# A change to a kernel

A Trainium2 kernel in Tile for eight cores. Each change is traced through the code before it is run; then its result is given, and at the end why.

## The inputs

From the reference program:

~~~python
kernel_name = 'mk_xattn_ffn_d1_seqx_r4_2a7713'
~~~

The reference program's inputs, by name, type and shape, before any split over the cores:

~~~text
x: bfloat16 [2, 1024, 256]
ctx_1024: bfloat16 [2, 64, 256]
L0_xattn_W1: bfloat16 [256, 256]
L0_xattn_b1: bfloat16 [256]
L0_xattn_W2: bfloat16 [256, 256]
L0_xattn_b2: bfloat16 [256]
L0_xattn_gamma: bfloat16 [256]
L0_xattn_beta: bfloat16 [256]
L0_ffn_Wr: bfloat16 [8, 256]
L0_ffn_W1: bfloat16 [8, 1024, 256]
L0_ffn_W2: bfloat16 [8, 256, 512]
~~~

## The kernel

This version passes the check below.

~~~python
from contextlib import ExitStack
from concourse import mybir
from concourse.libnrt import PhysicalAddress, logical_to_physical_core_id
from concourse.kernels.custom_comms.operand import get_peer_info
BF = mybir.dt.bfloat16
F32 = mybir.dt.float32
U32 = mybir.dt.uint32
ACT = mybir.ActivationFunctionType
ALU = mybir.AluOpType
ET = mybir.EngineType
GROUP = [list(range(8))]
NCH = 4
CAP = 128
LIMIT = CAP
def input_shard_spec():
    return {
        "x": (None, ("core_a", "core_b", "hbm"), None),
        "L0_ffn_W1": (("core_a", "core_b", "hbm"), None, None),
        "L0_ffn_W2": (("core_a", "core_b", "hbm"), None, None),
    }
def kernel(tc, ins, outs):
    nc = tc.nc
    V, S, G, T = nc.vector, nc.scalar, nc.gpsimd, nc.tensor
    out = outs[0]
    TT = range(2)
    with ExitStack() as es:
        pool = es.enter_context(tc.sbuf_pool(name="sb", bufs=1))
        wk = es.enter_context(tc.sbuf_pool(name="wk", bufs=2))
        hk = es.enter_context(tc.sbuf_pool(name="hk", bufs=4))
        pp = es.enter_context(tc.psum_pool(name="pp", bufs=8))
        es.enter_context(tc.manual_schedule(engines={ET.PE, ET.DVE, ET.Activation, ET.Pool, ET.SP}))
        def ps(shape, dt=F32):
            return pp.tile(shape, dt, name="ps")
        w1n = pool.tile([128, 8, 256], BF, name="w1n")
        w2n = pool.tile([128, 2, 512], BF, name="w2n")
        x_sb = pool.tile([128, 2, 256], BF, name="x_sb")
        ctx_sb = pool.tile([128, 256], BF, name="ctx_sb")
        w1x = pool.tile([128, 2, 256], BF, name="w1x")
        w2x = pool.tile([128, 2, 256], BF, name="w2x")
        rows = [pool.tile([1, 256], BF, name=f"row{i}") for i in range(4)]
        gb = [pool.tile([128, 256], BF, name=f"gb{i}") for i in range(2)]
        wr_sb = pool.tile([8, 256], BF, name="wr_sb")
        ld = nc.sync.dma_start
        ld(out=x_sb[:], in_=ins["x"].rearrange("t p c -> p t c"))
        nc.scalar.dma_start(out=ctx_sb[:], in_=ins["ctx_1024"].rearrange("b u c -> (b u) c"))
        ld(out=w1n[:], in_=ins["L0_ffn_W1"][0].rearrange("(t p) c -> p t c", p=128))
        ld(out=w2n[:], in_=ins["L0_ffn_W2"][0].rearrange("(t p) f -> p t f", p=128))
        for i, k in enumerate(("gamma", "beta", "b1")):
            ld(out=rows[i][:], in_=ins["L0_xattn_" + k][None, :])
        ld(out=w1x[:], in_=ins["L0_xattn_W1"].rearrange("(t p) c -> p t c", p=128))
        ld(out=rows[3][:], in_=ins["L0_xattn_b2"][None, :])
        ld(out=w2x[:], in_=ins["L0_xattn_W2"].rearrange("(t p) c -> p t c", p=128))
        ones_b = pool.tile([128, 128], BF, name="ones_b")
        V.memset(ones_b[:], 1.0)
        cst = pool.tile([128, 3], F32, name="cst")
        for i, v in enumerate((1.0, -0.5, 0.5)):
            V.memset(cst[:, i:i + 1], v)
        ones_f = pool.tile([128, 128], F32, name="ones_f")
        V.memset(ones_f[:], 1.0)
        warm = pool.tile([128, 1], F32, name="warm")
        S.activation(out=warm[:], in_=cst[:, 0:1], func=ACT.Exp)
        ident = pool.tile([128, 128], BF, name="ident")
        G.affine_select(out=ident[:], in_=ones_b[:], pattern=[[-1, 128]], compare_op=ALU.is_equal, fill=0.0, base=0, channel_multiplier=1)
        tri = pool.tile([128, 128], BF, name="tri")
        G.affine_select(out=tri[:], in_=ones_b[:], pattern=[[1, 128]], compare_op=ALU.is_gt, fill=0.0, base=0, channel_multiplier=-1)
        cum = [pool.tile([128, 128], BF, name=f"cum{t}") for t in TT]
        V.scalar_tensor_tensor(out=cum[0][:], in0=ident[:], scalar=-128.0, in1=tri[:], op0=ALU.mult, op1=ALU.add)
        V.scalar_tensor_tensor(out=cum[1][:], in0=ident[:], scalar=128.0, in1=tri[:], op0=ALU.mult, op1=ALU.subtract)
        G.dma_start(out=wr_sb[:], in_=ins["L0_ffn_Wr"][:, :])
        for i, k in enumerate(("gamma", "beta")):
            G.dma_start(out=gb[i][:], in_=ins["L0_xattn_" + k][None, :].broadcast_to([128, 256]))
        ident_f = pool.tile([128, 128], F32, name="ident_f")
        G.affine_select(out=ident_f[:], in_=ones_f[:], pattern=[[-1, 128]], compare_op=ALU.is_equal, fill=0.0, base=0, channel_multiplier=1)
        iota8 = pool.tile([128, 8], F32, name="iota8")
        G.iota(iota8[:], pattern=[[1, 8]], base=0, channel_multiplier=0, allow_small_or_imprecise_dtypes=True)
        iot = [pool.tile([128, 128], BF, name=f"iot{t}") for t in TT]
        G.iota(iot[0][:], pattern=[[1, 128]], base=-128, channel_multiplier=0, allow_small_or_imprecise_dtypes=True)
        G.iota(iot[1][:], pattern=[[1, 128]], base=1, channel_multiplier=0, allow_small_or_imprecise_dtypes=True)
        D = [dict() for _ in TT]
        def wt(t, key, shape, dt=F32):
            D[t][key] = wk.tile(shape, dt, name=key)
            return D[t][key]
        def bn(t, src, key):
            st = wt(t, key + "st", [128, 6])
            V.bn_stats(out=st[:], in_=src)
        def agg(t, key):
            mv = wt(t, key + "mv", [128, 2])
            V.bn_aggr(out=mv[:], in_=D[t][key + "st"][:])
        def rstd(t, eps, key, dt=F32, power=1):
            ve = wt(t, key + "ve", [128, 1])
            V.tensor_scalar(out=ve[:], in0=D[t][key + "mv"][:, 1:2], scalar1=eps, scalar2=None, op0=ALU.add)
            rs = wt(t, key + "rs", [128, 1], dt)
            G.tensor_tensor(out=rs[:], in0=ve[:], in1=cst[:, power:power + 1], op=ALU.pow)
        def aggr(t, eps, key, *k):
            agg(t, key)
            rstd(t, eps, key, *k)
        mine = [pool.tile([128, 768], BF, name=f"mine{j}") for j in range(NCH)]
        every = [pool.tile([128, 8, 768], BF, name=f"every{j}") for j in range(NCH)]
        own = {}
        cc_es = ExitStack()
        cc1 = cc_es.enter_context(tc.collective(replica_groups=GROUP, shared_outs=[e[:] for e in every], sems=NCH))
        def own_t(j, part):
            if part == 0:
                own[j] = ps([128, 768], BF)
                for ct in range(2):
                    for vg in range(2):
                        o = (ct * 2 + vg) * 128
                        T.transpose(own[j][:, o:o + 128], w1n[:, vg * 4 + j, ct * 128:(ct + 1) * 128], ident[:])
            else:
                for ct in range(2):
                    T.transpose(own[j][:, 512 + ct * 128:512 + (ct + 1) * 128], w2n[:, ct, j * 128:(j + 1) * 128], ident[:])
        def own_send(j):
            cc1.remote_dma_broadcast_einops(every[j][:], mine[j][:], remote_sem=cc1.sems[j], repeat="R p f -> S p R f")
        dm = ps([128, 128])
        def spin(n):
            for _ in range(n):
                T.matmul(dm[:], lhsT=ones_b[:], rhs=ones_b[:], start=True, stop=True)
        x1 = [pool.tile([128, 256], F32, name=f"x1_{t}") for t in TT]
        xb = [pool.tile([128, 256], F32, name=f"xb{t}") for t in TT]
        gbc = pool.tile([128, 2, 2], F32, name="gbc")
        bcol = pool.tile([128, 2], BF, name="bcol")
        b1r = pool.tile([128, 256], BF, name="b1r")
        b2r = pool.tile([128, 256], BF, name="b2r")
        srs = [pool.tile([128, 128], BF, name=f"sr{t}") for t in TT]
        pes = [pool.tile([128, 128], BF, name=f"pe{t}") for t in TT]
        for r in (*pes, b1r, b2r, *srs):
            V.memset(r[:], 0.0)
        gw = pool.tile([128, 2, 8], F32, name="gw")
        wh = pool.tile([128, 2, 2, 8], BF, name="wh")
        xg = [pool.tile([128, 2, 2, CAP], BF, name=f"xg{pr}") for pr in range(4)]
        def attn_y(t):
            d = D[t]
            y = wt(t, "y", [128, 256], BF)
            V.scalar_tensor_tensor(out=y[:], in0=d["va"][:], scalar=d["ri"][:], in1=d["q"][:], op0=ALU.mult, op1=ALU.add)
            p = d["yTp"] = ps([128, 2, 128], BF)
            for ct in range(2):
                T.transpose(p[:, ct, :], y[:, ct * 128:(ct + 1) * 128], ident[:])
            d["yT"] = [wk.tile([128, 128], BF, name=f"yT{ct}") for ct in range(2)]
        def yt(t):
            for ct in range(2):
                S.activation(out=D[t]["yT"][ct][:], in_=D[t]["yTp"][:, ct, :], func=ACT.Copy, scale=gbc[:, 0, ct:ct + 1])
        def attn_h(t):
            d = D[t]
            p = d["hp"] = ps([128, 2, 128])
            for dt in range(2):
                for ct in range(2):
                    T.matmul(p[:, dt, :], lhsT=w1x[:, ct, dt * 128:(dt + 1) * 128], rhs=d["yT"][ct][:], start=(ct == 0 and dt == 0), stop=False, skip_group_check=True)
        def std_row(t):
            d = D[t]
            p = ps([1, 128], BF)
            T.transpose(p[:], d["brs"][:], ident[:])
            d["sr"] = srs[t]
            V.tensor_copy(srs[t][0:1, :], p[:])
        def relu(t):
            d = D[t]
            for dt in range(2):
                T.matmul(d["hp"][:, dt, :], lhsT=b1r[:, dt * 128:(dt + 1) * 128], rhs=d["sr"][:], start=False, stop=True, skip_group_check=True)
            hid = wt(t, "hid", [128, 2, 128], BF)
            S.activation(out=hid[:], in_=d["hp"][:], func=ACT.Relu)
        def z_a(t):
            d = D[t]
            z = d["z"] = ps([128, 256])
            T.matmul(z[:], lhsT=d["sr"][:], rhs=b2r[:], start=True, stop=False)
            for ct in range(2):
                T.matmul(z[:, ct * 128:(ct + 1) * 128], lhsT=d["yT"][ct][:], rhs=ident[:], start=False, stop=False, skip_group_check=True)
        def z_b(t):
            d = D[t]
            for dt in range(2):
                T.matmul(d["z"][:], lhsT=d["hid"][:, dt, :], rhs=w2x[:, dt, :], start=False, stop=(dt == 1))
        def zt_a(t):
            d = D[t]
            zt = d["zT"] = ps([128, 2, 128])
            for ct in range(2):
                T.matmul(zt[:, ct, :], lhsT=b2r[:, ct * 128:(ct + 1) * 128], rhs=d["sr"][:], start=(ct == 0), stop=False, skip_group_check=True)
                T.matmul(zt[:, ct, :], lhsT=ident[:], rhs=d["yT"][ct][:], start=False, stop=False, skip_group_check=True)
        def zt_b(t):
            d = D[t]
            for ct in range(2):
                for dt in range(2):
                    T.matmul(d["zT"][:, ct, :], lhsT=w2x[:, dt, ct * 128:(ct + 1) * 128], rhs=d["hid"][:, dt, :], start=False, stop=(dt == 1), skip_group_check=True)
            zs = wt(t, "zs", [128, 2, 128])
            S.copy(zs[:], d["zT"][:])
        def ve2(t):
            v = wt(t, "ve2", [128, 1])
            V.tensor_scalar(out=v[:], in0=D[t]["bve"][:], scalar1=1e-6, scalar2=None, op0=ALU.mult)
        def stats_z(t):
            d = D[t]
            bn(t, d["z"][:], "c")
            aggr(t, d["ve2"][:], "c")
        def xlogit(t):
            d = D[t]
            p = ps([128, 8])
            n = 0
            for src in (d["xT"], bcol):
                for i in range(2):
                    for ct in range(2):
                        l = src[:, ct, :] if src is not bcol else bcol[:, ct:ct + 1].broadcast_to([128, 128])
                        T.matmul(p[:], lhsT=l, rhs=wh[:, i, ct, :], start=(n == 0), stop=(n == 7))
                        n += 1
            xl = wt(t, "xl", [128, 8])
            S.copy(xl[:], p[:])
        def zlogit(t):
            d = D[t]
            p = d["lgp"] = ps([128, 8])
            for ct in range(2):
                T.matmul(p[:], lhsT=d["zs"][:, ct, :], rhs=gw[:, ct, :], start=(ct == 0), stop=(ct == 1))
        def x1_a(t):
            a = wt(t, "a", [128, 256])
            V.scalar_tensor_tensor(out=a[:], in0=D[t]["z"][:], scalar=D[t]["cmv"][:, 0:1], in1=gb[0][:], op0=ALU.subtract, op1=ALU.mult)
        def x1_b(t):
            d = D[t]
            V.scalar_tensor_tensor(out=x1[t][:], in0=d["a"][:], scalar=d["crs"][:], in1=xb[t][:], op0=ALU.mult, op1=ALU.add)
        def stats_x1(t):
            d = D[t]
            bn(t, x1[t][:], "d")
            aggr(t, 1e-5, "d")
        def norm(t):
            d = D[t]
            nm = wt(t, "nm", [128, 1])
            V.tensor_scalar(out=nm[:], in0=d["dmv"][:, 0:1], scalar1=d["drs"][:], scalar2=-1.0, op0=ALU.mult, op1=ALU.mult)
            xn = wt(t, "xn", [128, 256], BF)
            S.activation(out=xn[:], in_=x1[t][:], func=ACT.Identity, scale=d["drs"][:], bias=nm[:])
        def route(t):
            d = D[t]
            lg = wt(t, "lg", [128, 8])
            V.scalar_tensor_tensor(out=lg[:], in0=d["lgp"][:], scalar=d["crs"][:], in1=d["xl"][:], op0=ALU.mult, op1=ALU.add)
            yield
            m8 = wt(t, "m8", [128, 8])
            V.max(out=m8[:], in_=lg[:])
            yield
            mk = wt(t, "mk", [128, 9], BF)
            V.tensor_scalar(out=mk[:, 0:8], in0=lg[:], scalar1=m8[:, 1:2], scalar2=None, op0=ALU.is_ge)
            p = ps([128, 8])
            T.matmul(p[:], lhsT=cum[t][:], rhs=mk[:, 0:8], start=True, stop=True)
            yield
            pb = wt(t, "pb", [128, 8])
            V.tensor_copy(pb[:], p[:])
            d["sh"] = [wk.tile([128, 2, CAP], BF, name=f"sh{pr}") for pr in range(4)]
            yield
        def onehot(t, e, eng=V):
            eng.tensor_scalar(out=D[t]["sh"][e // 2][:, e % 2, :], in0=iot[t][:], scalar1=D[t]["pb"][:, e:e + 1], scalar2=None, op0=ALU.is_equal)
        def gather(pr):
            p = ps([128, 2, 2, CAP])
            e = pr * 2
            for ct in range(2):
                for t in TT:
                    T.matmul(p[:, ct, :, :], lhsT=D[t]["xn"][:, ct * 128:(ct + 1) * 128], rhs=D[t]["sh"][pr][:], start=(t == 0 and ct == 0), stop=(t == 1), skip_group_check=True)
            S.copy(xg[pr][:], p[:])
        xp = []
        spin(18)
        for t in TT:
            p = ps([128, 2, 128], BF)
            xp.append(p)
            for ct in range(2):
                T.transpose(p[:, ct, :], x_sb[:, t, ct * 128:(ct + 1) * 128], ident[:])
            wt(t, "xT", [128, 2, 128], BF)
        spin(6)
        ks = pool.tile([128, 1], F32, name="ks")
        kj = pool.tile([128, 256], BF, name="kj")
        S.activation(out=kj[:], in_=ctx_sb[:], func=ACT.Copy, scale=1.0 / 256, accum_out=ks[:])
        S.copy(D[0]["xT"][:], xp[0][:])
        S.copy(D[1]["xT"][:], xp[1][:])
        bn(0, x_sb[:, 0, :], "a")
        bn(1, x_sb[:, 1, :], "a")
        aggr(0, 1e-5, "a")
        kc = pool.tile([128, 256], BF, name="kc")
        V.tensor_scalar(out=kc[:], in0=ctx_sb[:], scalar1=ks[:], scalar2=None, op0=ALU.subtract)
        kp = ps([128, 2, 128], BF)
        for ct in range(2):
            T.transpose(kp[:, ct, :], kc[:, ct * 128:(ct + 1) * 128], ident[:])
        spin(4)
        aggr(1, 1e-5, "a")
        kct = [pool.tile([128, 2, 64], BF, name=f"kct{t}") for t in TT]
        for t in TT:
            V.tensor_scalar(out=kct[t][:], in0=kp[:, :, t * 64:(t + 1) * 64], scalar1=1.0 / 16, scalar2=None, op0=ALU.mult)
        ws = [pool.tile([8, 1], F32, name=f"ws{i}") for i in range(2)]
        wj = pool.tile([8, 256], BF, name="wj")
        wc = [pool.tile([8, 256], F32, name=f"wc{i}") for i in range(2)]
        wg = pool.tile([8, 256], F32, name="wg")
        S.activation(out=wj[:], in_=wr_sb[:], func=ACT.Copy, scale=1.0 / 256, accum_out=ws[0][:])
        G.tensor_scalar(out=wc[0][:], in0=wr_sb[:], scalar1=ws[0][:], scalar2=None, op0=ALU.subtract)
        G.tensor_tensor(out=wg[:], in0=wc[0][:], in1=gb[0][0:8, :], op=ALU.mult)
        for t in TT:
            p = D[t]["sc"] = ps([128, 64])
            for ct in range(2):
                T.matmul(p[:], lhsT=D[t]["xT"][:, ct, :], rhs=kct[t][:, ct, :], start=(ct == 0), stop=(ct == 1))
        own_t(0, 0)
        spin(8)
        own_t(0, 1)
        for t in TT:
            mx = wt(t, "mx", [128, 1])
            V.reduce_max(mx[:], D[t]["sc"][:], axis=mybir.AxisListType.X)
        for t in TT:
            d = D[t]
            nb = wt(t, "nb", [128, 1])
            V.tensor_scalar(out=nb[:], in0=d["mx"][:], scalar1=d["ars"][:], scalar2=-1.0, op0=ALU.mult, op1=ALU.mult)
            pe = pes[t]
            sm = wt(t, "sm", [128, 1])
            S.activation(out=pe[:, t * 64:(t + 1) * 64], in_=d["sc"][:], func=ACT.Exp, bias=nb[:], scale=d["ars"][:], accum_out=sm[:])
            wt(t, "pT", [128, 128], BF)
            d["pTp"] = ps([128, 128], BF)
            T.transpose(d["pTp"][:], pe[:], ident[:])
            d["va"] = ps([128, 256])
        def qn(t):
            q = wt(t, "q", [128, 256])
            V.tensor_scalar(out=q[:], in0=x_sb[:, t, :], scalar1=D[t]["amv"][:, 0:1], scalar2=D[t]["ars"][:], op0=ALU.subtract, op1=ALU.mult)
        qn(0)
        qn(1)
        for t in TT:
            ri = wt(t, "ri", [128, 1])
            V.reciprocal(ri[:], D[t]["sm"][:])
            V.tensor_copy(D[t]["pT"][:], D[t]["pTp"][:])
        S.copy(mine[0][:], own[0][:])
        for t in TT:
            T.matmul(D[t]["va"][:], lhsT=D[t]["pT"][:], rhs=kc[:], start=True, stop=True)
        gp = ps([128, 2, 2])
        for i in range(2):
            for ct in range(2):
                T.matmul(gp[:, i, ct:ct + 1], lhsT=rows[i][:, ct * 128:(ct + 1) * 128], rhs=ones_b[0:1, 0:1], start=True, stop=True)
        G.tensor_tensor(out=xb[0][:], in0=x_sb[:, 0, :], in1=gb[1][:], op=ALU.add)
        own_send(0)
        S.activation(out=wj[:], in_=wg[:], func=ACT.Copy, scale=1.0 / 256, accum_out=ws[1][:])
        attn_y(0)
        V.tensor_copy(gbc[:], gp[:])
        V.tensor_copy(bcol[:], gp[:, 1, :])
        own_t(1, 0)
        attn_y(1)
        bn(0, D[0]["y"][:], "b")
        bn(1, D[1]["y"][:], "b")
        agg(0, "b")
        agg(1, "b")
        G.tensor_tensor(out=b2r[0:1, :], in0=rows[1][:], in1=rows[3][:], op=ALU.add)
        G.tensor_scalar(out=wc[1][:], in0=wg[:], scalar1=ws[1][:], scalar2=None, op0=ALU.subtract)
        rstd(0, 1e-6, "b", BF, 2)
        rstd(1, 1e-6, "b", BF, 2)
        yt(0)
        yt(1)
        own_t(1, 1)
        S.copy(mine[1][:], own[1][:])
        p = ps([1, 256])
        T.matmul(p[:], lhsT=ones_b[0:1, 0:1], rhs=rows[2][:], start=True, stop=False)
        for ct in range(2):
            T.matmul(p[:], lhsT=bcol[:, ct:ct + 1], rhs=w1x[:, ct, :], start=False, stop=(ct == 1))
        attn_h(0)
        S.copy(b1r[0:1, :], p[:])
        attn_h(1)
        spin(2)
        std_row(0)
        p = ps([128, 2, 2, 8])
        for i in range(2):
            for ct in range(2):
                T.transpose(p[:, i, ct, :], wc[i][:, ct * 128:(ct + 1) * 128], ident_f[0:8, 0:8])
        std_row(1)
        G.tensor_tensor(out=xb[1][:], in0=x_sb[:, 1, :], in1=gb[1][:], op=ALU.add)
        own_send(1)
        relu(0)
        z_a(0)
        relu(1)
        V.tensor_copy(gw[:], p[:, 1, :, :])
        V.tensor_copy(wh[:, 0, :, :], p[:, 0, :, :])
        V.tensor_tensor(out=wh[:, 1, :, :], in0=p[:, 0, :, :], in1=wh[:, 0, :, :], op=ALU.subtract)
        z_a(1)
        z_b(0)
        zt_a(0)
        z_b(1)
        ve2(0)
        ve2(1)
        stats_z(0)
        x1_a(0)
        stats_z(1)
        zt_b(0)
        zt_a(1)
        zt_b(1)
        xlogit(0)
        xlogit(1)
        own_t(2, 0)
        zlogit(0)
        own_t(2, 1)
        zlogit(1)
        S.activation(out=warm[:], in_=cst[:, 0:1], func=ACT.Silu)
        S.copy(mine[2][:], own[2][:])
        own_t(3, 0)
        own_t(3, 1)
        S.copy(mine[3][:], own[3][:])
        spin(10)
        r0, r1 = route(0), route(1)
        x1_b(0)
        next(r0)
        x1_a(1)
        next(r0)
        bn(0, x1[0][:], "d")
        next(r0)
        x1_b(1)
        agg(0, "d")
        next(r1)
        bn(1, x1[1][:], "d")
        rstd(0, 1e-5, "d")
        next(r1)
        agg(1, "d")
        spin(6)
        next(r0)
        rstd(1, 1e-5, "d")
        own_send(2)
        next(r1)
        spin(10)
        onehot(0, 0)
        onehot(0, 1)
        norm(0)
        next(r1)
        onehot(1, 0)
        onehot(1, 1)
        xn = wt(1, "xn", [128, 256], BF)
        V.tensor_scalar(out=xn[:], in0=x1[1][:], scalar1=D[1]["dmv"][:, 0:1], scalar2=D[1]["drs"][:], op0=ALU.subtract, op1=ALU.mult)
        own_send(3)
        for t in TT:
            for e in (6, 7):
                onehot(t, e, G)
        for e in (2, 4):
            for t in TT:
                for i in range(2):
                    onehot(t, e + i)
        for j in range(NCH):
            cc1.wait_inc(cc1.sems[j], 16, acquire=[every[j][:]])
        cc_es.close()
        gs = pool.tile([128, 8], F32, name="gs")
        shT = [pool.tile([128, 2, 2, 128], BF, name=f"shT{pr}") for pr in range(4)]
        wms = []
        def gates():
            for t in TT:
                d = D[t]
                dl = wt(t, "dl", [128, 1])
                V.tensor_tensor(out=dl[:], in0=d["m8"][:, 1:2], in1=d["m8"][:, 0:1], op=ALU.subtract)
                V.tensor_scalar(out=dl[:], in0=dl[:], scalar1=d["drs"][:], scalar2=0.5, op0=ALU.mult, op1=ALU.mult)
            yield
            for t in TT:
                th = wt(t, "th", [128, 1])
                S.activation(out=th[:], in_=D[t]["dl"][:], func=ACT.Tanh)
            yield
            for t in TT:
                d = D[t]
                w1 = wt(t, "w1", [128, 1])
                V.tensor_scalar(out=w1[:], in0=d["th"][:], scalar1=0.5, scalar2=0.5, op0=ALU.mult, op1=ALU.add)
                k0 = wt(t, "k0", [128, 8])
                V.tensor_scalar(out=k0[:], in0=d["lg"][:], scalar1=d["m8"][:, 0:1], scalar2=d["th"][:], op0=ALU.is_ge, op1=ALU.mult)
            yield
            for t in TT:
                d = D[t]
                wm = wt(t, "wm", [128, 8], BF)
                V.tensor_scalar(out=d["mk"][:, 8:9], in0=d["m8"][:, 2:3], scalar1=d["m8"][:, 1:2], scalar2=256.0, op0=ALU.is_ge, op1=ALU.mult)
                V.scalar_tensor_tensor(out=wm[:], in0=d["mk"][:, 0:8], scalar=d["w1"][:], in1=d["k0"][:], op0=ALU.mult, op1=ALU.subtract)
            yield
            p = ps([128, 9])
            for t in TT:
                T.matmul(p[:], lhsT=ones_b[:], rhs=D[t]["mk"][:], start=(t == 0), stop=(t == 1))
            V.tensor_scalar(out=cnt[:, 0:8], in0=p[:, 0:8], scalar1=p[:, 8:9], scalar2=None, op0=ALU.add)
            V.reduce_max(cnt[:, 8:9], cnt[:, 0:8], axis=mybir.AxisListType.X)
            V.tensor_copy(cnt_i[:], cnt[0:1, :])
            V.tensor_scalar(out=fits[:], in0=cnt[:, 0:8], scalar1=float(LIMIT), scalar2=None, op0=ALU.is_le)
            yield
            slot_gates()
            yield
            over.append(tokens(8))
            yield
        cnt = pool.tile([128, 9], F32, name="cnt")
        cnt_i = pool.tile([1, 9], mybir.dt.int32, name="cnt_i")
        fits = pool.tile([128, 8], F32, name="fits")
        over = []
        def tokens(e):
            return nc.values_load(cnt_i[0:1, e:e + 1], engines=[ET.PE, ET.DVE, ET.Activation], min_val=0, max_val=131072)
        def dense():
            xT = pool.tile([128, 2, 256], BF, name="xnT")
            wd = [pool.tile([128, 8], F32, name=f"wd{t}") for t in TT]
            for t in TT:
                d = D[t]
                p = ps([128, 2, 128], BF)
                for ct in range(2):
                    T.transpose(p[:, ct, :], d["xn"][:, ct * 128:(ct + 1) * 128], ident[:])
                V.tensor_copy(xT[:, :, t * 128:(t + 1) * 128], p[:])
                i8 = pool.tile([128, 8], U32, name=f"i8{t}")
                V.max_index(out=i8[:], in_max=d["m8"][:], in_values=d["lg"][:])
                i8f = pool.tile([128, 2], F32, name=f"i8f{t}")
                V.tensor_copy(i8f[:], i8[:, 0:2])
                w0 = pool.tile([128, 1], F32, name=f"w0{t}")
                V.tensor_scalar(out=w0[:], in0=d["th"][:], scalar1=-0.5, scalar2=0.5, op0=ALU.mult, op1=ALU.add)
                wa = pool.tile([128, 8], F32, name=f"wa{t}")
                V.tensor_scalar(out=wa[:], in0=iota8[:], scalar1=i8f[:, 0:1], scalar2=w0[:], op0=ALU.is_equal, op1=ALU.mult)
                V.tensor_scalar(out=wd[t][:], in0=iota8[:], scalar1=i8f[:, 1:2], scalar2=d["w1"][:], op0=ALU.is_equal, op1=ALU.mult)
                V.tensor_tensor(out=wd[t][:], in0=wd[t][:], in1=wa[:], op=ALU.add)
            def up(e, j):
                h = hd[j % 3]
                for vg in (1, 0):
                    for ct in range(2):
                        o = (ct * 2 + vg) * 128
                        T.matmul(h[:, vg, :], lhsT=every[j][:, e, o:o + 128], rhs=xT[:, ct, :], start=(ct == 0), stop=(ct == 1))
                sg = sgd[j]
                S.activation(out=sg[:], in_=h[:, 1, :], func=ACT.Silu)
                V.tensor_tensor(out=acd[j][:], in0=h[:, 0, :], in1=sg[:], op=ALU.mult)
            def down(e, j):
                for t in TT:
                    T.matmul(yd[:, t, :], lhsT=acd[j][:, t * 128:(t + 1) * 128], rhs=every[j][:, e, 512:768], start=(j == 0 and t == 0), stop=(j == NCH - 1), skip_group_check=True)
                if j == NCH - 1:
                    for t in TT:
                        V.scalar_tensor_tensor(out=x1[t][:], in0=yd[:, t, :], scalar=wd[t][:, e:e + 1], in1=x1[t][:], op0=ALU.mult, op1=ALU.add)
            for e in range(8):
                ne = tokens(e)
                with tc.If(ne > LIMIT, preferred_fallthrough_block=False):
                    for j in range(NCH + 2):
                        if j < NCH:
                            up(e, j)
                        if j >= 2:
                            down(e, j - 2)
        def slot_gates():
            p = ps([128, 8])
            for e in range(8):
                for t in TT:
                    T.matmul(p[:, e:e + 1], lhsT=D[t]["sh"][e // 2][:, e % 2, :], rhs=D[t]["wm"][:, e:e + 1], start=(t == 0), stop=(t == 1))
            V.tensor_tensor(out=gs[:], in0=p[:], in1=fits[:], op=ALU.mult)
        def slot_transpose(pr):
            p = ps([128, 2, 2, 128], BF)
            for t in TT:
                for i in range(2):
                    T.transpose(p[:, t, i, :], D[t]["sh"][pr][:, i, :], ident[:])
            V.tensor_copy(shT[pr][:], p[:])
        yb = [ps([128, 2, 256]) for _ in range(3)]
        yp = [yb[e // 2][:, e % 2, :] for e in range(6)] + [ps([128, 256])[:] for _ in range(2)]
        steps = [(j, pr) for j in range(NCH) for pr in range(4)]
        acts = {}
        def first(k):
            j, pr = steps[k]
            ev = every[j]
            h = ps([128, 2, 2, CAP])
            for vg in (1, 0):
                for i in range(2):
                    for ct in range(2):
                        o = (ct * 2 + vg) * 128
                        T.matmul(h[:, vg, i, :], lhsT=ev[:, pr * 2 + i, o:o + 128], rhs=xg[pr][:, ct, i, :], start=(ct == 0), stop=(ct == 1))
            sg = hk.tile([128, 2, CAP], BF, name="sg")
            S.activation(out=sg[:], in_=h[:, 1, :, :], func=ACT.Silu)
            ac = acts[k] = hk.tile([128, 2, CAP], BF, name="ac")
            V.tensor_tensor(out=ac[:], in0=h[:, 0, :, :], in1=sg[:], op=ALU.mult)
        def second(k):
            j, pr = steps[k]
            for i in range(2):
                T.matmul(yp[pr * 2 + i], lhsT=acts[k][:, i, :], rhs=every[j][:, pr * 2 + i, 512:768], start=(j == 0 and (i == 0 or pr == 3)), stop=(j == NCH - 1), skip_group_check=True)
        acc = None
        ys = [pool.tile([128, 256], BF, name=f"ys{e}") for e in range(8)]
        def combine(pr):
            es2 = (2 * pr, 2 * pr + 1)
            for e in es2:
                if pr == 2 or e == 7:
                    V.tensor_scalar(out=ys[e][:], in0=yp[e], scalar1=gs[:, e:e + 1], scalar2=None, op0=ALU.mult)
                else:
                    S.activation(out=ys[e][:], in_=yp[e], func=ACT.Copy, scale=gs[:, e:e + 1])
        def scatter(pr, t):
            for e in (2 * pr, 2 * pr + 1):
                T.matmul(acc[t][:], lhsT=shT[pr][:, t, e % 2, :], rhs=ys[e][:], start=(e == 0), stop=(e == 7), skip_group_check=True)
        n = len(steps)
        g = gates()
        slot_transpose(0)
        gather(0)
        gather(1)
        slot_transpose(1)
        for k in range(n + 2):
            if k < n:
                first(k)
            if k < 2:
                gather(k + 2)
            if k >= 2:
                second(k - 2)
            if k > 1:
                next(g, None)
            if k in (9, 10):
                slot_transpose(k - 7)
            if k == n:
                acc = [ps([128, 256]) for _ in TT]
            if k >= n - 2:
                combine(k - (n - 2))
                if k == n:
                    scatter(0, 0)
        for pr in range(1, 4):
            scatter(pr, 0)
        for pr in range(4):
            scatter(pr, 1)
        hd = [ps([128, 2, 256]) for _ in range(3)]
        yd = ps([128, 2, 256])
        sgd = [pool.tile([128, 256], BF, name=f"sgd{j}") for j in range(NCH)]
        acd = [pool.tile([128, 256], BF, name=f"acd{j}") for j in range(NCH)]
        with tc.If(over[0] > LIMIT, preferred_fallthrough_block=False):
            dense()
        o_sb = [pool.tile([128, 256], BF, name=f"o{t}") for t in TT]
        o_in = [pool.tile([128, 8, 256], BF, name=f"oin{t}") for t in TT]
        ov = out.rearrange("t (r p) c -> p t r c", p=128)
        def at(arm, r):
            k = logical_to_physical_core_id(arm.logical - arm.logical % 8 + r, arm.node_id_4, trn_type="TRN2")
            return PhysicalAddress.from_phys(k, node_id=arm.node_id_4)
        def total(t):
            V.tensor_tensor(out=o_sb[t][:], in0=acc[t][:], in1=x1[t][:], op=ALU.add)
        with tc.collective(replica_groups=GROUP, shared_outs=[o[:] for o in o_in], sems=2) as cc:
            for arm in tc.SwitchCoreId([ET.Pool, ET.SP, ET.DVE], n=256):
                r = arm.logical % 8
                to = get_peer_info(arm.pa, at(arm, 0))
                n_in = sum(get_peer_info(at(arm, q), at(arm, 0)).peer_dma_mask.bit_count() for q in range(1, 8))
                if not r:
                    cc.wait_entry_barrier(synchronizes=[o[:] for o in o_in])
                for t in TT:
                    total(t)
                    if r:
                        cc.remote_dma(o_in[t][:, r, :], o_sb[t][:], remote_sem=cc.sems[t], pid=to.peer_pid, routing_id=to.peer_routing_id, dma_engine_mask=to.peer_dma_mask)
                    else:
                        nc.sync.dma_start(out=ov[:, t, 0, :], in_=o_sb[t][:])
                if not r:
                    for t in TT:
                        cc.wait_inc(cc.sems[t], n_in, acquire=[o_in[t][:]])
                        nc.sync.dma_start(out=ov[:, t, 1:8, :], in_=o_in[t][:, 1:8, :])
~~~

## The check

Each version is built for the chip and then run in the instruction-level simulator with its race detector on. The run must end, and the outputs must be finite and agree with the reference within bounds. A version can fail by a data race, a semaphore race, a deadlock, NaN or inf, wrong values, a read of memory that it has not written, or a refusal by the build. The simulator fills memory that was never written with NaN and refuses most reads of bytes that still belong to an earlier tile. Tile gives a tile its slot at its first write; tiles of one tag take their slots in the order in which the code first writes them, while other ready work may be reordered; a deadlock over slots is found when the kernel is built.

## Change 1, to the kernel above

~~~diff
--- before.py
+++ after.py
@@ -76,6 +76,12 @@
         iot = [pool.tile([128, 128], BF, name=f"iot{t}") for t in TT]
         G.iota(iot[0][:], pattern=[[1, 128]], base=-128, channel_multiplier=0, allow_small_or_imprecise_dtypes=True)
         G.iota(iot[1][:], pattern=[[1, 128]], base=1, channel_multiplier=0, allow_small_or_imprecise_dtypes=True)
+        cen0 = pool.tile([128, 256], BF, name="cen0")
+        V.memset(cen0[:], -1.0 / 256)
+        cen = [pool.tile([128, 256], BF, name=f"cen{ct}") for ct in range(2)]
+        for ct in range(2):
+            G.affine_select(out=cen[ct][:], in_=cen0[:], pattern=[[1, 256]], compare_op=ALU.not_equal, fill=255.0 / 256, base=-128 * ct, channel_multiplier=-1)
+        ceng = [pool.tile([128, 256], BF, name=f"ceng{ct}") for ct in range(2)]
         D = [dict() for _ in TT]
         def wt(t, key, shape, dt=F32):
             D[t][key] = wk.tile(shape, dt, name=key)
@@ -178,8 +184,15 @@
             for ct in range(2):
                 for dt in range(2):
                     T.matmul(d["zT"][:, ct, :], lhsT=w2x[:, dt, ct * 128:(ct + 1) * 128], rhs=d["hid"][:, dt, :], start=False, stop=(dt == 1), skip_group_check=True)
+            zb = wt(t, "zb", [128, 2, 128], BF)
+            S.copy(zb[:], d["zT"][:])
             zs = wt(t, "zs", [128, 2, 128])
             S.copy(zs[:], d["zT"][:])
+        def zgamma(t):
+            d = D[t]
+            p = d["zg"] = ps([128, 256])
+            for ct in range(2):
+                T.matmul(p[:], lhsT=d["zb"][:, ct, :], rhs=ceng[ct][:], start=(ct == 0), stop=(ct == 1))
         def ve2(t):
             v = wt(t, "ve2", [128, 1])
             V.tensor_scalar(out=v[:], in0=D[t]["bve"][:], scalar1=1e-6, scalar2=None, op0=ALU.mult)
@@ -204,12 +217,9 @@
             p = d["lgp"] = ps([128, 8])
             for ct in range(2):
                 T.matmul(p[:], lhsT=d["zs"][:, ct, :], rhs=gw[:, ct, :], start=(ct == 0), stop=(ct == 1))
-        def x1_a(t):
-            a = wt(t, "a", [128, 256])
-            V.scalar_tensor_tensor(out=a[:], in0=D[t]["z"][:], scalar=D[t]["cmv"][:, 0:1], in1=gb[0][:], op0=ALU.subtract, op1=ALU.mult)
         def x1_b(t):
             d = D[t]
-            V.scalar_tensor_tensor(out=x1[t][:], in0=d["a"][:], scalar=d["crs"][:], in1=xb[t][:], op0=ALU.mult, op1=ALU.add)
+            V.scalar_tensor_tensor(out=x1[t][:], in0=d["zg"][:], scalar=d["crs"][:], in1=xb[t][:], op0=ALU.mult, op1=ALU.add)
         def stats_x1(t):
             d = D[t]
             bn(t, x1[t][:], "d")
@@ -324,6 +334,7 @@
         V.tensor_copy(gbc[:], gp[:])
         V.tensor_copy(bcol[:], gp[:, 1, :])
         own_t(1, 0)
+        own_t(2, 0)
         attn_y(1)
         bn(0, D[0]["y"][:], "b")
         bn(1, D[1]["y"][:], "b")
@@ -336,6 +347,7 @@
         yt(0)
         yt(1)
         own_t(1, 1)
+        own_t(2, 1)
         S.copy(mine[1][:], own[1][:])
         p = ps([1, 256])
         T.matmul(p[:], lhsT=ones_b[0:1, 0:1], rhs=rows[2][:], start=True, stop=False)
@@ -343,7 +355,10 @@
             T.matmul(p[:], lhsT=bcol[:, ct:ct + 1], rhs=w1x[:, ct, :], start=False, stop=(ct == 1))
         attn_h(0)
         S.copy(b1r[0:1, :], p[:])
+        S.copy(mine[2][:], own[2][:])
         attn_h(1)
+        for ct in range(2):
+            V.tensor_tensor(out=ceng[ct][:], in0=cen[ct][:], in1=gb[0][:], op=ALU.mult)
         spin(2)
         std_row(0)
         p = ps([128, 2, 2, 8])
@@ -353,6 +368,7 @@
         std_row(1)
         G.tensor_tensor(out=xb[1][:], in0=x_sb[:, 1, :], in1=gb[1][:], op=ALU.add)
         own_send(1)
+        own_send(2)
         relu(0)
         z_a(0)
         relu(1)
@@ -366,52 +382,39 @@
         ve2(0)
         ve2(1)
         stats_z(0)
-        x1_a(0)
         stats_z(1)
         zt_b(0)
         zt_a(1)
         zt_b(1)
+        zgamma(0)
         xlogit(0)
+        zlogit(0)
+        zgamma(1)
         xlogit(1)
-        own_t(2, 0)
-        zlogit(0)
-        own_t(2, 1)
         zlogit(1)
         S.activation(out=warm[:], in_=cst[:, 0:1], func=ACT.Silu)
-        S.copy(mine[2][:], own[2][:])
         own_t(3, 0)
         own_t(3, 1)
-        S.copy(mine[3][:], own[3][:])
         spin(10)
         r0, r1 = route(0), route(1)
         x1_b(0)
+        bn(0, x1[0][:], "d")
+        x1_b(1)
+        bn(1, x1[1][:], "d")
+        aggr(0, 1e-5, "d")
+        aggr(1, 1e-5, "d")
+        for _ in range(3):
+            next(r0)
+            next(r1)
+        spin(10)
+        norm(0)
         next(r0)
-        x1_a(1)
-        next(r0)
-        bn(0, x1[0][:], "d")
-        next(r0)
-        x1_b(1)
-        agg(0, "d")
-        next(r1)
-        bn(1, x1[1][:], "d")
-        rstd(0, 1e-5, "d")
-        next(r1)
-        agg(1, "d")
-        spin(6)
-        next(r0)
-        rstd(1, 1e-5, "d")
-        own_send(2)
-        next(r1)
-        spin(10)
         onehot(0, 0)
         onehot(0, 1)
-        norm(0)
         next(r1)
         onehot(1, 0)
         onehot(1, 1)
-        xn = wt(1, "xn", [128, 256], BF)
-        V.tensor_scalar(out=xn[:], in0=x1[1][:], scalar1=D[1]["dmv"][:, 0:1], scalar2=D[1]["drs"][:], op0=ALU.subtract, op1=ALU.mult)
-        own_send(3)
+        norm(1)
         for t in TT:
             for e in (6, 7):
                 onehot(t, e, G)
@@ -419,6 +422,10 @@
             for t in TT:
                 for i in range(2):
                     onehot(t, e + i)
+        gather(0)
+        gather(1)
+        S.copy(mine[3][:], own[3][:])
+        own_send(3)
         for j in range(NCH):
             cc1.wait_inc(cc1.sems[j], 16, acquire=[every[j][:]])
         cc_es.close()
@@ -557,8 +564,6 @@
         n = len(steps)
         g = gates()
         slot_transpose(0)
-        gather(0)
-        gather(1)
         slot_transpose(1)
         for k in range(n + 2):
             if k < n:
~~~

### Trace

**Step 1. Hunks in order.**
- H1: SBUF `cen0`, `cen[0..1]`, `ceng[0..1]`, each [128, 256] BF. One DVE memset and two Pool `affine_select`.
- H2: in `zt_b`, a BF copy `zb` of `zT` (tag `zb`, pool `wk`, two slots). New `zgamma` with PSUM tile `zg` of tag `ps`.
- H3: `x1_a` and tag `a` go; `x1_b` reads `zg`.
- H4 and H5: `own_t(2, ...)` moves up beside `own_t(1, ...)`.
- H6: `S.copy(mine[2])` moves up; DVE writes `ceng`.
- H7: `own_send(2)` follows `own_send(1)`.
- H8: `zgamma` is called, logits are reordered, `x1_a` calls go, statistics and routing are reordered, `norm(1)` replaces the DVE form of `xn`.
- H9 and H10: `gather(0)`, `gather(1)`, `S.copy(mine[3])`, `own_send(3)` sit before the waits.

**Step 2. Contents of `cen`.** The affine value is `f - p - 128*ct`. `not_equal` keeps -1/256 where it is nonzero, and `fill=255.0 / 256` lands where f = p + 128*ct. For ct=0, p=0 this is column 0; for p=127, column 127; for ct=1, p=0, column 128. 255/256 needs eight significant bits, which BF holds. So `cen[ct]` is rows 128*ct onward of I - 1/256. `cen0` is written by `V.memset` before Pool reads it; Pool touches SBUF only. The kernel already uses `affine_select` with other compares on BF.

**Step 3. `ceng` and the algebra.** `V.tensor_tensor(out=ceng[ct][:], in0=cen[ct][:], in1=gb[0][:], op=ALU.mult)` scales column f by gamma[f]; `gb[0]` comes from the Pool broadcast DMA. Both inputs start at partition 0, so the two-quadrant hazard does not arise. `zT[:, ct, :]` has channels on partitions and tokens on the free axis, since it accumulates `b2r` x `sr`, `yT` and `w2x` x `hid`, the transpose of `z`. With `lhsT=d["zb"][:, ct, :]` as [channel, token], the product is the sum over k of z[k](delta - 1/256)gamma[f] = (z[f] - mean)gamma[f]. That is what the removed `x1_a` gave. `x1_b` then multiplies by `crs` and adds `xb`, as before.

**Step 4. Is precision enough?** `zb` rounds z to BF, and the diagonal 255/256*gamma is rounded once more; off-diagonal terms are gamma/256, exact. The error is a few parts in a thousand of each channel of the normalised term, of the order of the BF rounding already on `xn` and `o_sb`. Expert choice depends on `lg`, which uses F32 `zs`, `gw`, `crs` and `xl`; none is replaced. A flip of top-2 choice is therefore not introduced. The check's bounds are not printed, which leaves a small residue.

**Step 5. PSUM slots: do eight banks suffice?** `dm` lives from the first spin to the last.
- At `own_t(1, 0)`: `dm`, `va1`, `yTp0`, `own1`; `gp` is freed by the two copies just before. `own_t(2, 0)` makes five.
- `attn_y(1)`: `va1` is consumed for `y`, then `yTp1`: `dm`, `yTp0`, `own1`, `own2`, `yTp1`, five.
- The [1, 256] `p` comes after the `mine[1]` copy: `dm`, `own2`, `p`; `hp0` makes four. `mine[2]` is copied before `attn_h(1)`.
- `std_row(1)`: `dm`, `hp0`, `hp1`, the weight tile, the row: five.
- `zt_a(0)`: `dm`, `z0`, `z1`, `zT0`. `z` now ends at `stats_z`.
- After `zlogit(1)`: `dm`, `zg0`, `lgp0`, `zg1`, `lgp1`, five; the `xlogit` tiles end at `S.copy(xl)`. `own3` makes six.
- After `x1_b` and `lg`: `dm`, `own3`, two route tiles. `dm` ends at `spin(10)`.
- `gather(0)`, `gather(1)`: `own3` plus two.

No first write needs a bank whose last reader lies later in the code. The main loop starts with both gathers done, as before.

**Step 6. Queue cycles.** Pool now runs `own_send(2)` before the `crs` powers. It needs `mine[2]`, copied on ScalarE after `yt(1)`, `mine[1]` and `b1r`. Those need `gbc`, PE work and `bcol`; `brs` is not needed by them and is in any case issued earlier on Pool. No link returns to a later Pool instruction.

At the end, Pool's `own_send(3)` needs `S.copy(mine[3])`, queued behind `S.copy(xg[0])` and `S.copy(xg[1])`. Those need `xn` for both tiles and `sh0`, `sh1`, written by DVE. `xn` needs `drs`, from Pool powers queued earlier. The Pool one-hots for experts 6 and 7 precede the send and need only `pb` and `iot`. No cycle.

**Step 7. Route generators.** Three rounds produce `lg`, `m8`, then `mk` with the prefix matmul, for both tiles. The fourth `next` makes `pb` and `sh`. `next(r0)` precedes `onehot(0, 0)` and `next(r1)` precedes `onehot(1, 0)`. `lg` needs `xl`, `lgp` and `crs`, all written earlier. Four calls each, as before.

**Step 8. Are the moved gathers fed?** `gather(0)` reads `sh0`: `onehot(t, 0)` and `onehot(t, 1)` for both t. `gather(1)` reads `sh1`: the loop `e in (2, 4)` writes experts 2 and 3 at its first trip. `xn` is set by `norm(0)` and `norm(1)` under `D[t]["xn"]`, which `dense` also reads. `gather` at k=0 and 1 handles pairs 2 and 3, so all four are covered once.

**Step 9. Sends and semaphores.** Each chunk still has one send, on `cc1.sems[j]`, and one wait of 16 with `acquire=[every[j][:]]`. `mine[2]` and `mine[3]` are each written once before their send, and never again. `own_send(1)` and `own_send(2)` may be in flight together, but on different semaphores and buffers. The Trainium skill warns against two transfers sharing one semaphore; that is not the case here. The inside of the broadcast helper is not printed.

**Step 10. Operands and stale names.** `x1_b` has one PSUM tensor, `zg`, with `xb` and `crs` in SBUF. The PSUM page's limit of one PSUM tensor input per VectorE instruction holds. `zg` is [128, 256] F32, 1 KiB, written whole by a two-matmul group alone in its bank. The `zb` and `zs` copies read `zT` after its last matmul, on one queue. No call to `x1_a` and no read of tag `a` remains. SBUF grows by 2560 + 1024 - 2048 bytes, while `every` at 48 KiB is by far the largest item; space is not close.

**Step 11. Weighing.** No race, cycle, unwritten read or illegal operand was found. The riskiest new access is `x1_b` reading `zg` in place of `a`; it is closed by the `zgamma` matmul pair over `zb` and `ceng`, which equals the centred, gamma-scaled z. The residue is BF rounding and the unseen send helper. The forecast is a pass.

Verdict before the run: it passes the check (chance of passing: 87 in 100).

### Result

The version deadlocked.

~~~text
concourse.bass_interp.DeadlockException: Deadlock detected!
Tile cen0_162 (needed by I-164, InstTensorScalarAffineSelect from kernel.py::83) is waiting for a slot of tag 'cen0' (without tag= or offset=, a tile's tag is its name) of pool 'sb' (bufs=1); all of that tag's slots are held by cen0_160.
If the tiles on a line above must be live at the same time, raise bufs= for their tag or give some of them another tag.
Core 0, ins I-169, InstRegisterMove from kernel.py::83 deadlocked waiting for instruction I-164, InstTensorScalarAffineSelect from kernel.py::83 to start in instruction I-169
Core 0, ins I-167, InstTensorScalarAffineSelect from kernel.py::83 deadlocked waiting for instruction I-169, InstRegisterMove from kernel.py::83 to start in instruction I-167
Core 0, ins I-181, InstRemoteDMABroadcastHostgenTriggerAnt from kernel.py::107 deadlocked waiting for instruction I-167, InstTensorScalarAffineSelect from kernel.py::83 to start in instruction I-181
Core 0, ins I-182, InstRegisterAlu from kernel.py::107 deadlocked waiting for instruction I-181, InstRemoteDMABroadcastHostgenTriggerAnt from kernel.py::107 to start in instruction I-182
Core 0, ins I-254, InstTensorTensor from kernel.py::99 deadlocked waiting for instruction I-182, InstRegisterAlu from kernel.py::107 to start in instruction I-254
Core 0, ins I-269, InstTensorTensor from kernel.py::99 deadlocked waiting for instruction I-254, InstTensorTensor from kernel.py::99 to start in instruction I-269
Core 0, ins I-281, InstTensorScalarPtr from kernel.py::291 deadlocked waiting for instruction I-269, InstTensorTensor from kernel.py::99 to start in instruction I-281
Core 0, ins I-282, InstTensorTensor from kernel.py::292 deadlocked waiting for instruction I-281, InstTensorScalarPtr from kernel.py::291 to complete in instruction I-282
Core 0, ins I-309, InstTensorScalarPtr from kernel.py::306 deadlocked waiting for instruction I-254, InstTensorTensor from kernel.py::99 to complete in instruction I-309
[cut]
~~~

## Why change 1 failed

Another version passed the same check. Against the failing version:

~~~diff
--- before.py
+++ after.py
@@ -76,7 +76,7 @@
         iot = [pool.tile([128, 128], BF, name=f"iot{t}") for t in TT]
         G.iota(iot[0][:], pattern=[[1, 128]], base=-128, channel_multiplier=0, allow_small_or_imprecise_dtypes=True)
         G.iota(iot[1][:], pattern=[[1, 128]], base=1, channel_multiplier=0, allow_small_or_imprecise_dtypes=True)
-        cen0 = pool.tile([128, 256], BF, name="cen0")
+        cen0 = pool.tile([128, 256], BF, name="cenb")
         V.memset(cen0[:], -1.0 / 256)
         cen = [pool.tile([128, 256], BF, name=f"cen{ct}") for ct in range(2)]
         for ct in range(2):
~~~

Without `tag=`, a tile's tag is its name; the message says so, and the language rule is that tiles of one tag share `bufs` slots. The change creates `pool.tile([128, 256], BF, name="cen0")` for the base tile, and then `name=f"cen{ct}"`, which for ct=0 is also "cen0". Pool `sb` has `bufs=1`, so two tiles compete for one slot.

`V.memset(cen0[:], -1.0 / 256)` is the first write of the base tile and takes the slot (`cen0_160`). The first `G.affine_select` (ct=0, I-164) must write `cen[0]` (`cen0_162`) while reading `cen0`. Its output waits for the slot, but the slot is freed only after all readers of the base tile have finished. Those are I-164 itself and the ct=1 select, named "cen1", which is I-167. I-164 therefore waits on its own completion, and I-167 stands behind it through I-169. The remaining printed lines are instructions stuck behind that, among them the broadcast I-181.

The repair renames the base tile "cenb". It then has its own slot, and `cen[0]` is the sole holder of "cen0". This cures the cycle: both tiles must be live together, and now they are.

On a chip. The build stops while the instructions are being ordered, so no program exists and nothing reaches a chip.

The trace in hindsight. Step 1 missed the fault first. It listed "SBUF `cen0`, `cen[0..1]`, `ceng[0..1]`" by Python variable, not by pool tag. Expanding `f"cen{ct}"` at ct=0 gives "cen0", the name of the tile two lines above, in a pool opened with `bufs=1`. Step 2 then checked that the memset precedes the select, but not whether the select's output had a slot.

Step 6 looked for cycles only among sends and gathers. Its "No cycle" holds for those, but Step 11's "No race, cycle" stretches it to the whole change and is false, and the forecast of a pass with it; the cycle sits in the setup, before any of those. Step 10's growth of 2560 bytes counts five separate buffers of 512 bytes. As written there are four tags ("cen0", "cen1", "ceng0", "ceng1"), or 2048 bytes; 2560 holds only after the repair. The PSUM, gather and algebra steps did not touch the fault, and the passing version keeps those lines.

To carry over. When a change adds tiles to a `bufs=1` pool, expand every f-string name and compare it with all other names in that pool. An operation that reads one tile and first writes another of the same single-slot tag can never start.
